# A change to a kernel

A Trainium2 kernel in Tile for eight cores. Each change is traced through the code before it is run; then its result is given, and at the end why.

## The inputs

From the reference program:

~~~python
kernel_name = 'mk_adaln_d1_jaxref_r8_7ec6e3'
~~~

The reference program's inputs, by name, type and shape, before any split over the cores:

~~~text
L0_attn_hidden_states: bfloat16 [4, 1024, 256]
L0_attn_W_qkv: bfloat16 [256, 8192]
L0_attn_W_z: bfloat16 [256, 4096]
L0_attn_W_b: bfloat16 [256, 32]
L0_attn_W_a: bfloat16 [256, 32]
L0_attn_conv_w: bfloat16 [8192, 4]
L0_attn_conv_b: bfloat16 [8192]
L0_attn_dt_bias: bfloat16 [32]
L0_attn_A_log: bfloat16 [32]
L0_attn_norm_gamma: bfloat16 [128]
L0_attn_W_out: bfloat16 [4096, 256]
L0_ffn_w_gate_up: bfloat16 [2048, 256]
L0_ffn_w_down: bfloat16 [256, 1024]
L0_c: bfloat16 [4, 256]
L0_wmod: bfloat16 [256, 1536]
~~~

## The kernel

This version passes the check below. Parts that the changes do not touch are left out, as marked.

~~~python
import concourse.bass as bass
from concourse import mybir
from concourse.libnrt import PhysicalAddress
from concourse.kernels.custom_comms.operand import DstId, remote_transfer
from concourse.kernels.custom_comms.subchip_allgather import NODE, plan
BF = mybir.dt.bfloat16
F32 = mybir.dt.float32
A = mybir.AluOpType
F = mybir.ActivationFunctionType
BIG = 30000.0
NH = 16
NC = 8
def input_shard_spec():
    b = ("core_a", "core_b")
    return {
        "L0_attn_hidden_states": (b, None, None),
        "L0_c": (b, None),
        "L0_attn_W_z": (None, "hbm"),
        "L0_attn_W_b": (None, "hbm"),
        "L0_attn_W_a": (None, "hbm"),
        "L0_attn_W_out": ("hbm", None),
        "L0_attn_dt_bias": ("hbm",),
        "L0_attn_A_log": ("hbm",),
    }
def kernel(tc, ins, outs):
    nc = tc.nc
    V, S, G, T, D = nc.vector, nc.scalar, nc.gpsimd, nc.tensor, nc.sync
# ... lines 28 to 30 left out
    part_d = nc.dram_tensor("part_d", [1024, 256], BF)
    import contextlib
    with contextlib.ExitStack() as es:
        pool = lambda name, bufs=1, **k: es.enter_context(tc.tile_pool(name=name, bufs=bufs, **k))
# ... lines 35 to 38 left out
        PSN = {"x": 3, "b": 2, "y": 2}
        def psum(tag, dt=F32, cols=512):
            return ps.tile([128, cols], dt, name=tag, tag=tag, bufs=PSN[tag])
        nwp = pool("nw")
        I32 = mybir.dt.int32
        def rsqrt(out, x, n, tag="f"):
            t = nwp.tile([128, 32], I32, name="nw_t" + tag, bufs=1)
            u = nwp.tile([128, 32], F32, name="nw_u" + tag, bufs=1)
            V.tensor_scalar(t[:, 0:n], x.bitcast(I32), 1, None, A.logical_shift_right)
            V.tensor_scalar(t[:, 0:n], t[:, 0:n], -1.0, 1597463007.0, A.mult, A.add)
            y = t[:, 0:n].bitcast(F32)
            for it in range(3):
                V.tensor_tensor(u[:, 0:n], y, y, A.mult)
                V.scalar_tensor_tensor(u[:, 0:n], u[:, 0:n], -0.5, x, A.mult, A.mult)
                V.scalar_tensor_tensor(out if it == 2 else y, u[:, 0:n], 1.5, y, A.add, A.mult)
        def weave(*items):
            live = [[g, float(n), 0, bg] for g, n, bg in [(i + (False,))[:3] for i in items]]
            while any(not l[3] for l in live):
                l = min(live, key=lambda l: (l[2] + 1) / l[1])
                try:
                    next(l[0])
                    l[2] += 1
                except StopIteration:
                    live.remove(l)
        def chain(*gens):
            for g in gens:
                yield from g
        ident = cp.tile([128, 128], BF, name="ident")
        ident_f = cp.tile([128, 128], F32, name="ident_f")
        ones_b = cp.tile([128, 128], BF, name="ones_b")
        mask_big = cp.tile([128, 128], BF, name="mask_big")
        cbv = cp.tile([128, 128], BF, name="cbv")
        onehot = lambda c: ident[:, c:c + 1].to_broadcast([128, 128])
        TT = [cp.tile([128, NH, 128], BF, name=f"TT{i}") for i in range(2)]
        WS = [cp.tile([128, NH, 128], BF, name=f"W{i}") for i in range(2)]
        mask16 = cp.tile([128, 4, 16], BF, name="mask16")
        Y0 = [cp.tile([128, 8, 4, 32], BF, name=f"Y0_{i}") for i in range(2)]
        Yd = [cp.tile([128, 576], BF, name=f"Yd_{i}") for i in range(2)]
        Y2d = cp.tile([128, 576], BF, name="Y2d")
        rnP = cp.tile([128, 128], F32, name="rnP")
        rstP = cp.tile([128, 128], F32, name="rstP")
        ssb = ps.tile([128, 512], F32, name="ssb", tag="ss", bufs=1)
        d2s = [dr.tile([2, 64, 32, 32], BF, name=f"d2_{i}") for i in range(2)]
        e_d = [dr.tile([128, NH, 128], BF, name=f"e_d{n}") for n in range(NC)]
        cT = cp.tile([128, 2], BF, name="cT")
        wqk = cp.tile([128, 2, 2048], BF, name="wqk")
        wv = cp.tile([128, 2, 2048], BF, name="wv")
        wz = cp.tile([128, 2, 2048], BF, name="wz")
        wout = cp.tile([128, NH, 256], BF, name="wout")
        cwf = cp.tile([128, 32, 4], F32, name="cwf")
        cbqf = cp.tile([128, 16], F32, name="cbqf")
        hT = cp.tile([128, 2, 1027], BF, name="hT")
        modc = cp.tile([128, 4, 2], F32, name="modc")
        gbB = cp.tile([128, 256], BF, name="gbB")
        gaB = cp.tile([128, 256], F32, name="gaB")
        tails = cp.tile([128, 32, 3], BF, name="tails")
        diag = cp.tile([128, 64, 128], BF, name="diag")
        diagv = cp.tile([128, 64, 128], BF, name="diagv")
        gamC = cp.tile([128, 128], F32, name="gamC")
        dj = cp.tile([128, 128], BF, name="dj")
        neG = cp.tile([128, 128], F32, name="neG")
        rows_d = dr.tile([128, 4, 2, 128], BF, name="rows_d")
        expg_d = dr.tile([128, 128], BF, name="expg_d")
        es2 = es
        stg = es2.enter_context(tc.tile_pool(name="stg", bufs=2))
        QK, VT, AT, PT, RQ, D2, OG, OB = {}, {}, {}, {}, {}, {}, {}, {}
        def proj_raw(w, t, t0, s):
            cp_ = V.tensor_copy if s == 0 and w is wv else S.copy
            dst = stg.tile([128, 2, 259], BF, name="raw", bufs=4)
            pr = psum("y")
# ... lines 109 to 118 left out
        def proj_qk(s, gt=None):
            qk = stg.tile([128, 16, 256], BF, name="qk", bufs=3)
# ... lines 121 to 123 left out
            pnS = stg.tile([128, 2, 16], F32, name="pnS", bufs=1)
            def raw(t):
                raws[t] = proj_raw(wqk, t, 0, s)
                if s == 0:
                    for i in range(8):
                        V.tensor_scalar(diag[:, 4 * t + i, :], ident[:], cwf[:, t + i // 4, i % 4:i % 4 + 1], None, A.mult)
            def conv(t):
                pc = pcs[t] = psum("b" if s == 0 else "y")
                for j in range(2):
                    for i in range(4):
                        T.matmul(pc[:, 256 * j:256 * j + 256], lhsT=diag[:, 4 * (t + j) + i, :], rhs=raws[t][:, j, 3 - i:259 - i], start=(i == 0), stop=(i == 3))
            def act(t):
                for j in range(2):
                    S.activation(qk[:, t + j, :], pcs[t][:, 256 * j:256 * j + 256], F.Silu, bias=cbqf[:, t + j:t + j + 1])
            def norm(t):
                sq = stg.tile([128, 2, 256], BF, name="sqk", bufs=1)
                V.tensor_tensor(sq[:], qk[:, t:t + 2, :], qk[:, t:t + 2, :], A.mult)
                pn = psum("y")
                for cc in range(2):
                    for j in range(2):
                        c0 = cc * 2 + j
                        T.matmul(pn[:, c0:c0 + 1], lhsT=sq[:, j, cc * 128:cc * 128 + 128], rhs=ones_b[:, 0:1], start=True, stop=True)
                V.tensor_copy(pnS[:, :, t:t + 2], pn[:, 0:4].rearrange("p (a b) -> p a b", a=2))
            if s == 0:
                ops = dict(r=raw, c=conv, a=act, n=norm, g=lambda t: next(gt))
                for o in "r0 r2 r4 g g r6 c0 a0 c2 g r8 a2 c4 n0 r10 a4 c6 n2 g r12 a6 c8 n4 r14 a8 c10 n6 a10 c12 n8 a12 c14 n10 a14 n12 n14 g".split():
                    ops[o[0]](int(o[1:] or 0))
                    yield
            else:
                for t in range(0, 24, 2):
                    if t < 16:
# ... lines 155 to 163 left out
            rn0 = stg.tile([128, 2, 16], F32, name="rn0", bufs=1)
            rn1 = stg.tile([128, 2, 16], F32, name="rn1", bufs=1)
            rq = stg.tile([128, 2, 2, 8], F32, name="rq", bufs=3)
            RQ[s] = rq
            pn = pnS
            V.tensor_scalar(rn0[:, :, 0:8], pn[:, :, 0:8], 128.0, 128e-6, A.mult, A.add)
            V.tensor_scalar(rn0[:, :, 8:16], pn[:, :, 8:16], 1e-6, None, A.add)
            rsqrt(rn1[:].rearrange("p a b -> p (a b)"), rn0[:].rearrange("p a b -> p (a b)"), 32, "q")
            V.tensor_copy(rq[:, 0, :, :], rn1[:, :, 0:8])
# ... lines 173 to 177 left out
            rT = stg.tile([128, 128], BF, name="rT", bufs=1)
            V.tensor_copy(rT[:], prt)
            yield
            for cc in range(2):
                for t in range(0, 8, 4):
                    pb = psum("y")
                    for j in range(4):
                        T.matmul(pb[:, j * 128:j * 128 + 128], lhsT=onehot(cc * 8 + t + j), rhs=rT[:], start=True, stop=True)
                    kk = qk[:, 8 + t:12 + t, cc * 128:cc * 128 + 128]
                    V.tensor_tensor(kk, kk, pb[:].rearrange("p (a b) -> p a b", a=4), A.mult)
                    yield
        with tc.tile_pool(name="setup", bufs=1) as sp:
            cbq = sp.tile([128, 16], BF, name="cbq")
            ones_f = sp.tile([128, 128], F32, name="ones_f")
            upper_f = sp.tile([128, 128], F32, name="upper_f")
            upper = sp.tile([128, 128], BF, name="upper")
            mask_t = sp.tile([128, 64], F32, name="mask_t")
            mask_u = sp.tile([128, 64], F32, name="mask_u")
            wab = sp.tile([128, 2, 32], BF, name="wab")
            cwq = sp.tile([128, 32, 4], BF, name="cwq")
            gam = sp.tile([128, 1], BF, name="gam")
            gamf = sp.tile([128, 1], F32, name="gamf")
            dtb = sp.tile([128, NH], BF, name="dtb")
            alb = sp.tile([128, NH], BF, name="alb")
            wmod = sp.tile([128, 2, 1536], BF, name="wmod")
            xt = sp.tile([128, 8, 256], BF, name="xt")
            seta = stg.tile([128, 16, 256], BF, name="qk", bufs=3)[:].rearrange("p a (b c) -> p (a b) c", b=2)
            SETS = [(seta[:, 0:16, :], seta[:, 16:32, :]),
                    tuple(stg.tile([128, NH, 128], BF, name="pP", bufs=4)[:] for _ in range(2))]
            zt = stg.tile([128, NH, 128], BF, name="at", bufs=2)
            G.memset(zt[:], 0.0)
            z_d = dr.tile([128, NH, 128], BF, name="z_d")
            D.dma_start(out=cT[:], in_=c_d[0:1, :].rearrange("o (k p) -> p (o k)", p=128))
            S.dma_start(out=xt[:], in_=x_d[0, :, :].rearrange("(t p) d -> p t d", p=128))
            D.dma_start(out=wmod[:], in_=ins["L0_wmod"][:, :].rearrange("(k p) n -> p k n", p=128))
            for j in range(2):
                D.dma_start(out=wqk[:, :, 1024 * j:1024 * j + 1024],
                            in_=wqkv[:, bass.ds(half * 1024 + 2048 * j, 1024)].rearrange("(k p) n -> p k n", p=128))
                D.dma_start(out=cwq[:, 8 * j:8 * j + 8, :],
                            in_=cw[bass.ds(half * 1024 + 2048 * j, 1024), :].rearrange("(t p) k -> p t k", p=128))
                D.dma_start(out=cbq[:, 8 * j:8 * j + 8],
                            in_=cb[bass.ds(half * 1024 + 2048 * j, 1024)].rearrange("(t p) -> p t", p=128))
            S.dma_start(out=wab[:, :, 0:16], in_=ins["L0_attn_W_a"][:, :].rearrange("(k p) n -> p k n", p=128))
            S.dma_start(out=wab[:, :, 16:32], in_=ins["L0_attn_W_b"][:, :].rearrange("(k p) n -> p k n", p=128))
            S.dma_start(out=dtb[:], in_=ins["L0_attn_dt_bias"][:].unsqueeze(0).to_broadcast([128, NH]))
            S.dma_start(out=alb[:], in_=ins["L0_attn_A_log"][:].unsqueeze(0).to_broadcast([128, NH]))
            S.dma_start(out=gam[:], in_=ins["L0_attn_norm_gamma"][:].unsqueeze(1))
            D.dma_start(out=cwq[:, 16:32, :], in_=cw[bass.ds(half * 2048 + 4096, 2048), :].rearrange("(t p) k -> p t k", p=128))
            D.dma_start(out=wv[:], in_=wqkv[:, bass.ds(half * 2048 + 4096, 2048)].rearrange("(k p) n -> p k n", p=128))
            D.dma_start(out=wout[:], in_=ins["L0_attn_W_out"][:, :].rearrange("(h p) n -> p h n", p=128))
            D.dma_start(out=z_d[:, :, :], in_=zt[:])
            D.dma_start(out=wz[:], in_=ins["L0_attn_W_z"][:, :].rearrange("(k p) n -> p k n", p=128))
            for t in (*TT, *WS):
                D.dma_start(out=t[:], in_=z_d[:, :, :])
            for t in d2s:
                D.dma_start(out=t[:, :, :, :].rearrange("w (a b) c d -> (w a) (b c d)", a=64), in_=zt[:].rearrange("p a b -> p (a b)")[:, 0:1024])
            G.memset(ones_f[:], 1.0)
            G.affine_select(out=ident_f[:], in_=ones_f[:], pattern=[[-1, 128]], compare_op=A.is_equal, fill=0.0, base=0, channel_multiplier=1)
            G.affine_select(out=upper_f[:], in_=ones_f[:], pattern=[[1, 128]], compare_op=A.is_ge, fill=0.0, base=0, channel_multiplier=-1)
            G.affine_select(out=mask_t[:], in_=ones_f[:, 0:64], pattern=[[-32, 4], [0, 16]], compare_op=A.is_ge, fill=0.0, base=-16, channel_multiplier=1)
            G.affine_select(out=mask_u[:], in_=mask_t[:], pattern=[[32, 4], [0, 16]], compare_op=A.is_ge, fill=0.0, base=31, channel_multiplier=-1)
            G.tensor_copy(mask16[:].rearrange("p a b -> p (a b)"), mask_u[:])
            for t in (tails, rnP, rstP, *Y0, *Yd, Y2d):
                G.memset(t[:], 0.0)
            V.tensor_copy(ident[:], ident_f[:])
            V.tensor_copy(upper[:], upper_f[:])
            V.memset(ones_b[:], 1.0)
            V.memset(hT[:, :, 0:3], 0.0)
            V.memset(cbv[:], 0.0)
            D.dma_start(out=cbv[0:16, :], in_=cb[bass.ds(half * 2048 + 4096, 2048)].rearrange("(h c) -> h c", c=128))
            V.tensor_scalar(mask_big[:], upper[:], BIG, -BIG, A.mult, A.add)
            sc = sp.tile([128, 2], BF, name="sc")
            S.activation(sc[:], cT[:], F.Silu)
            eA = sp.tile([128, NH], F32, name="eA")
            S.activation(eA[:], alb[:], F.Exp)
            scb = sp.tile([128, 2, 128], BF, name="scb")
            V.tensor_copy(scb[:], sc[:].unsqueeze(2).to_broadcast([128, 2, 128]))
            st = sp.tile([128, 8, 6], F32, name="st")
            mv = sp.tile([128, 8, 2], F32, name="mv")
            rs = sp.tile([128, 8], F32, name="rs")
            rs0 = sp.tile([128, 8], F32, name="rs0")
            for t in range(8):
                V.bn_stats(st[:, t, :], xt[:, t, :])
                V.bn_aggr(mv[:, t, :], st[:, t, :])
            V.tensor_scalar(rs0[:], mv[:, :, 1], 1e-5, None, A.add)
            rsqrt(rs[:], rs0[:], 8)
            pm = psum("x")
            for m, blk in enumerate((0, 1, 3, 4)):
                for k2 in range(2):
                    col = m * 2 + k2
                    for k in range(2):
                        T.matmul(pm[:, col:col + 1], lhsT=wmod[:, k, blk * 256 + k2 * 128: blk * 256 + k2 * 128 + 128], rhs=sc[:, k:k + 1],
                                 start=(k == 0), stop=(k == 1))
            V.tensor_copy(modc[:].rearrange("p a b -> p (a b)"), pm[:, 0:8])
            V.tensor_scalar(modc[:, 1, :], modc[:, 1, :], 1.0, None, A.add)
            V.tensor_scalar(modc[:, 3, :], modc[:, 3, :], 1.0, None, A.add)
            xn = sp.tile([128, 8, 256], BF, name="xn")
            for g in range(2):
                for t in range(4 * g, 4 * g + 4):
                    V.tensor_scalar(xn[:, t, :], xt[:, t, :], mv[:, t, 0:1], rs[:, t:t + 1], A.subtract, A.mult)
                for k in range(2):
                    pt = psum("x", BF, 1024)
                    for t in range(4):
                        T.transpose(pt[:, t * 128:t * 128 + 128], xn[:, 4 * g + t, k * 128:k * 128 + 128], ident[:])
                    S.activation(hT[:, k, 3 + g * 512:3 + g * 512 + 512], pt[:, 0:512], F.Identity,
                                 scale=modc[:, 1, k:k + 1], bias=modc[:, 0, k:k + 1])
# ... lines 284 to 286 left out
            def gates():
# ... lines 288 to 292 left out
                ab = sp.tile([128, 8, 32], F32, name="ab")
                V.tensor_tensor(ab[:, :, 0:16], pab[:, 0:256].rearrange("p (c n) -> p c n", c=8)[:, :, 0:16],
                                dtb[:].unsqueeze(1).to_broadcast([128, 8, 16]), A.add)
                V.tensor_scalar(ab[:, :, 16:32], pab[:, 0:256].rearrange("p (c n) -> p c n", c=8)[:, :, 16:32], -1.0, None, A.mult)
                yield
                ax = sp.tile([128, 8, 32], F32, name="ax")
# ... lines 299 to 301 left out
                V.scalar_tensor_tensor(ab[:].rearrange("p a b -> p (a b)"), ab[:].rearrange("p a b -> p (a b)"), 0.0,
                                       ax[:].rearrange("p a b -> p (a b)"), A.max, A.add)
                gg = sp.tile([128, 8, NH], F32, name="gg")
                V.tensor_tensor(gg[:], ab[:, :, 0:16], eA[:].unsqueeze(1).to_broadcast([128, 8, NH]), A.mult)
# ... lines 306 to 308 left out
                pG = psum("x")
                T.matmul(pG[:, 0:128], lhsT=upper_f[:], rhs=gg2, start=True, stop=True)
                T.matmul(pG[:, 128:256], lhsT=ones_f[:], rhs=gg2, start=True, stop=True)
                Gt = sp.tile([128, 128], F32, name="Gt")
                Ct = sp.tile([128, 128], F32, name="Ct")
                lb = sp.tile([128, 8, NH], F32, name="lb")
# ... lines 315 to 317 left out
                djf = sp.tile([128, 2, 128], F32, name="djf")
                V.tensor_copy(djf[:, 0, :], pG[:, 128:256])
                V.tensor_tensor(djf[:, 1, :], djf[:, 0, :], Ct[:], A.add)
                pT = psum("x")
                T.transpose(pT[:, 0:128], Gt[:], ident_f[:])
                T.transpose(pT[:, 128:256], Ct[:], ident_f[:])
                gT = sp.tile([128, 128], F32, name="gT")
                V.tensor_copy(gT[:], pT[:, 0:128])
                rows = sp.tile([128, 4, 2, 128], BF, name="rows")
# ... lines 327 to 335 left out
                        T.matmul(pg[:, m * 256:m * 256 + 256], lhsT=scb[:, k, :], rhs=wmod[:, k, blk * 256:blk * 256 + 256],
                                 start=(k == 0), stop=(k == 1))
                g0 = sp.tile([128, 512], F32, name="g0")
                g1 = sp.tile([128, 512], F32, name="g1")
                V.tensor_copy(g0[:], pg[:])
                V.tensor_scalar(g1[:], g0[:], 0.0, 2.0, A.is_ge, A.mult)
                V.scalar_tensor_tensor(g0[:], g0[:], -1.0, g0[:], A.mult, A.max)
                V.tensor_scalar(g0[:], g0[:], 0.25, None, A.max)
                V.scalar_tensor_tensor(g1[:], g1[:], -1.0, g0[:], A.add, A.mult)
                V.tensor_copy(gbB[:], g1[:, 256:512])
                V.tensor_copy(gamf[:], gam[:])
                V.tensor_copy(gaB[:], g1[:, 0:256])
                V.tensor_scalar(gamf[:], gamf[:], 0.5, None, A.mult)
                V.tensor_scalar(wout[:], wout[:], gamf[:], None, A.mult)
                for t in range(16):
                    G.tensor_tensor(diagv[:, 4 * t:4 * t + 4, :], ident[:].unsqueeze(1).to_broadcast([128, 4, 128]),
                                    cwf[:, 16 + t, :].unsqueeze(2).to_broadcast([128, 4, 128]), A.mult)
                yield
                S.activation(gamC[:], djf[:, 0, :], F.Exp)
                S.activation(dj[:], djf[:, 1, :], F.Exp)
                S.activation(neG[:], Gt[:], F.Exp)
                V.tensor_scalar(neG[:], neG[:], -1.0, None, A.mult)
                expg = sp.tile([128, 128], BF, name="expg")
                S.activation(expg[:], gT[:], F.Exp)
                D.dma_start(out=expg_d[:, :], in_=expg[:])
                yield
            with tc.manual_schedule(engines={mybir.EngineType.Activation, mybir.EngineType.PE}):
                weave((proj_qk(0, gates()), 60))
        w1 = es2.enter_context(tc.tile_pool(name="w1", bufs=2))
        So = w1.tile([128, NH, 128], BF, name="Sst", bufs=1)
        EE = {}
        def load_rows(ns):
            for n in ns:
                b = 32 * (n % 4)
                for w in range(2):
                    D.dma_start(out=SETS[n // 4][w][b:b + 4, :, :], in_=rows_d[n * NH:n * NH + NH, :, w, :].rearrange("h r t -> r h t"))
        def decay(ns):
            for n in ns:
                el, er = SETS[n // 4]
                b = slice(32 * (n % 4), 32 * (n % 4) + 4)
                if n < 2:
                    et = EE[n] = w1.tile([128, NH, 128], BF, name="ee", bufs=2)
                for g in range(4):
                    hs = slice(4 * g, 4 * g + 4)
                    pe = psum("x")
                    p4 = pe[:].rearrange("p (a b) -> p a b", a=4)
                    mb = mask_big[:].unsqueeze(1).to_broadcast([128, 4, 128])
                    if n < 2:
                        T.matmul(p4, lhsT=ident[:], rhs=mb, start=True, stop=False)
                    for j in range(4):
                        T.matmul(pe[:, j * 128:j * 128 + 128], lhsT=el[b, 4 * g + j, :], rhs=er[b, 4 * g + j, :], start=(n >= 2), stop=(n >= 2 or j == 3))
                    if n >= 2:
                        V.tensor_tensor(p4, p4, mb, A.add)
                    if n < 2:
                        S.activation(et[:, hs, :].rearrange("p a b -> p (a b)"), pe[:], F.Exp)
                    else:
                        eg = w1.tile([128, 4, 128], BF, name="og", bufs=6)
                        S.activation(eg[:].rearrange("p a b -> p (a b)"), pe[:], F.Exp)
                        G.dma_start(out=e_d[n][:, hs, :], in_=eg[:])
                    yield
        def proj_v(s):
            if s not in VT:
                VT[s] = [stg.tile([128, NH, 128], BF, name="vt", bufs=3) for _ in range(2)]
            vt = VT[s]
            rv = {}
            def conv(q, cc):
                pv = psum("y")
                for j in range(4):
                    r = rv[2 * q + j // 2]
                    T.matmul(pv[:, j * 128:j * 128 + 128], lhsT=onehot(4 * q + j), rhs=cbv[:], start=True, stop=False)
                    for i in range(4):
                        c0 = 3 + cc * 128 - i
                        T.matmul(pv[:, j * 128:j * 128 + 128], lhsT=r[:, j % 2, c0:c0 + 128], rhs=diagv[:, 16 * q + 4 * j + i, :],
                                 start=False, stop=(i == 3))
                S.activation(vt[cc][:, 4 * q:4 * q + 4, :].rearrange("p a b -> p (a b)"), pv[:], F.Silu)
            for q in range(5):
                for u in range(2):
                    if q < 4:
                        rv[2 * q + u] = proj_raw(wv, 4 * q + 2 * u, 16, s)
                        yield
                    if q > 0:
                        conv(q - 1, u)
                        yield
        def prep(n):
            s, cc = n // 2, n % 2
            if n >= 2:
                EE[n] = w1.tile([128, NH, 128], BF, name="ee", bufs=2)
                D.dma_start(out=EE[n][:], in_=e_d[n][:, :, :])
            tk = slice(cc * 128, cc * 128 + 128)
            qk = QK[s]
            at = stg.tile([128, NH, 128], BF, name="at", bufs=2)
            pP = stg.tile([128, NH, 128], BF, name="pP", bufs=4)
            AT[n], PT[n] = at, pP
            ee = EE[n]
            for g in range(4):
                pk = psum("b")
                for w in range(2):
                    for j in range(2):
                        kh = 2 * g + j
                        T.matmul(pk[:, (2 * w + j) * 128:(2 * w + j) * 128 + 128], lhsT=qk[:, 8 + kh, tk], rhs=qk[:, 8 * (1 - w) + kh, tk], start=True, stop=True)
                kks = w1.tile([128, 2, 2, 128], BF, name="kks", bufs=2)
                S.copy(kks[:].rearrange("p a b c -> p (a b c)"), pk[:])
                e4 = ee[:, 4 * g:4 * g + 4, :].rearrange("p (a b) c -> p a b c", b=2)
                for w, dst in ((0, at), (1, pP)):
                    V.tensor_tensor(dst[:, 4 * g:4 * g + 4, :].rearrange("p (a b) c -> p a b c", b=2),
                                    kks[:, w, :, :].unsqueeze(2).to_broadcast([128, 2, 2, 128]), e4, A.mult)
                yield
        def inv(n):
            E = V if n < 2 else G
            d1 = drp.tile([64, 32, 32], BF, name="d1")
            for r in range(4):
                D.dma_start(out=d1[16 * r:16 * r + 16, :, :].rearrange("h j i -> j h i"), in_=AT[n][32 * r:32 * r + 32, :, 32 * r:32 * r + 32])
            a16 = w1.tile([128, 16, 16], BF, name="a16", bufs=2)
            t16 = w1.tile([128, 16, 16], F32, name="t16", bufs=2)
            tmp = w1.tile([128, 16, 16], BF, name="tmp16", bufs=2)
            o16 = w1.tile([128, 2, 16, 16], BF, name="o16", bufs=2)
            for u in range(2):
                us = slice(16 * u, 16 * u + 16)
                D.dma_start(out=a16[64 * u:64 * u + 64, :, :], in_=d1[:, us, us])
            E.memset(t16[:], 0.0)
            E.memset(t16[:].rearrange("p a b -> p (a b)")[:, ::17], 1.0)
            yield
            for j in range(15):
                m = 15 - j
                E.tensor_tensor(tmp[:, :m, :j + 1], a16[:, j, j + 1:].unsqueeze(2).to_broadcast([128, m, j + 1]),
                                t16[:, j:j + 1, :j + 1].to_broadcast([128, m, j + 1]), A.mult)
                E.tensor_tensor(t16[:, j + 1:, :j + 1], t16[:, j + 1:, :j + 1], tmp[:, :m, :j + 1], A.subtract)
                yield
            for w in range(2):
                E.tensor_copy(o16[:, w, :, :], t16[:] if w == 0 else t16[:].rearrange("p a b -> p b a"))
                for u in range(2):
                    us = slice(16 * u, 16 * u + 16)
                    D.dma_start(out=d2s[n % 2][w, :, us, us], in_=o16[64 * u:64 * u + 64, w, :, :])
            yield
        def merge(n):
            tt, at, W, d2 = TT[n % 2], AT[n], WS[n % 2], d2s[n % 2]
            b = [slice(32 * r, 32 * r + 32) for r in range(4)]
            G.memset(W[b[1], :, 0:32], 0.0)
            for w, dst in ((0, W), (1, tt)):
                for r in range(4):
                    (G if w == 1 and n < 2 else D).dma_start(out=dst[b[r], :, b[r]], in_=d2[w, 16 * r:16 * r + 16, :, :].rearrange("h i c -> i h c"))
            yield
            MM = lambda out, lhsT, rhs: T.matmul(out, lhsT=lhsT, rhs=rhs, start=True, stop=True)
            for step in range(6):
                for g8 in range(2):
                    half_step(step, g8, tt, at, W, MM)
                    yield
        def half_step(step, g8, tt, at, W, MM):
# ... lines 484 to 530 left out
            elif step == 4:
                p4 = psum("b")
                v4 = p4[:].rearrange("p (h c) -> p h c", h=8)
                for i, h in enumerate(hd):
                    MM(v4[:, i, :], at[:, h, :], W[:, h, 0:64])
                S.copy(y2v[64:128, :, :], v4[64:128, :, :])
            else:
                p5 = psum("b")
                v5 = p5[:].rearrange("p (h c) -> p h c", h=8)
# ... lines 540 to 542 left out
        def seq(n):
            s, cc = n // 2, n % 2
            tk = slice(cc * 128, cc * 128 + 128)
            tt, qk, vt, pP = TT[cc], QK[s], VT[s][cc], PT[n]
            ogs = OG[n] = {}
            ktok = w1.tile([128, 8, 128], BF, name="ktok", bufs=1)
            if n < NC - 1:
                pt = psum("x", BF, 1024)
                for kh in range(8):
                    T.transpose(pt[:, kh * 128:kh * 128 + 128], qk[:, 8 + kh, tk], ident[:])
                S.copy(ktok[:].rearrange("p a b -> p (a b)"), pt[:])
            bbs, qgs, kds, rrs, uus, tzs = {}, {}, {}, {}, {}, {}
            def st0(q):
                kv = slice(2 * q, 2 * q + 2)
                if n < NC - 1:
                    kd = w1.tile([128, 4, 128], BF, name="kd", bufs=2)
# ... lines 559 to 564 left out
                if q % 2 == 0:
                    bbs[q // 2] = w1.tile([128, 8, 128], BF, name="bb", bufs=2)
                    D.dma_start(out=bbs[q // 2][:], in_=expg_d[n * NH + 4 * q:n * NH + 4 * q + 8, :].unsqueeze(0).to_broadcast([128, 8, 128]))
                b4 = bbs[q // 2][:, 4 * (q % 2):4 * (q % 2) + 4, :].rearrange("p (a b) c -> p a b c", b=2)
                qg = qgs[q] = w1.tile([128, 4, 128], BF, name="qg", bufs=2)
                V.tensor_tensor(qg[:].rearrange("p (a b) c -> p a b c", b=2),
                                qk[:, 2 * q:2 * q + 2, tk].unsqueeze(2).to_broadcast([128, 2, 2, 128]), b4, A.mult)
            def st1(q):
                if n == 0:
                    return
                p1 = psum("x")
                for j in range(4):
                    T.matmul(p1[:, j * 128:j * 128 + 128], lhsT=qk[:, 8 + 2 * q + j // 2, tk], rhs=So[:, 4 * q + j, :], start=True, stop=True)
                rr = rrs[q] = w1.tile([128, 4, 128], BF, name="rr", bufs=2)
                for j in range(4):
                    h = 4 * q + j
                    V.scalar_tensor_tensor(rr[:, j, :], p1[:, j * 128:j * 128 + 128], neG[:, n * NH + h:n * NH + h + 1], vt[:, h, :], A.mult, A.add)
            def stz(q):
                pz = psum("x")
                for j in range(4):
                    h = 4 * q + j
                    for k in range(2):
                        T.matmul(pz[:, j * 128:j * 128 + 128], lhsT=wz[:, k, h * 128:h * 128 + 128],
                                 rhs=hT[:, k, 3 + n * 128:3 + n * 128 + 128], start=(k == 0), stop=(k == 1))
                tz = tzs[q] = w1.tile([128, 4, 128], BF, name="tz", bufs=1)
                S.activation(tz[:].rearrange("p a b -> p (a b)"), pz[:], F.Tanh, scale=0.5)
            def st2(q):
                p2 = psum("x")
                for j in range(4):
                    T.matmul(p2[:, j * 128:j * 128 + 128], lhsT=tt[:, 4 * q + j, :],
                             rhs=rrs[q][:, j, :] if n > 0 else vt[:, 4 * q + j, :], start=True, stop=True)
                uu = uus[q] = w1.tile([128, 4, 128], BF, name="uu", bufs=2)
                S.copy(uu[:].rearrange("p a b -> p (a b)"), p2[:])
            def st3(q):
                hs = slice(4 * q, 4 * q + 4)
                uu = uus[q]
                p4 = psum("x")
                for j in range(4):
                    h = 4 * q + j
                    if n > 0:
                        T.matmul(p4[:, j * 128:j * 128 + 128], lhsT=So[:, h, :], rhs=qgs[q][:, j, :], start=True, stop=False)
                    T.matmul(p4[:, j * 128:j * 128 + 128], lhsT=uu[:, j, :], rhs=pP[:, h, :], start=(n == 0), stop=True)
                sq = w1.tile([128, 4, 128], BF, name="osq", bufs=1)
                S.activation(sq[:].rearrange("p a b -> p (a b)"), p4[:], F.Square)
                og = ogs[q] = w1.tile([128, 4, 128], BF, name="og", bufs=6)
                V.scalar_tensor_tensor(og[:].rearrange("p a b -> p (a b)"), tzs[q][:].rearrange("p a b -> p (a b)"), 1.0, p4[:], A.add, A.mult)
                if n < NC - 1:
                    p3 = psum("x")
                    for j in range(4):
                        T.matmul(p3[:, j * 128:j * 128 + 128], lhsT=kds[q][:, j, :], rhs=uu[:, j, :], start=True, stop=True)
                    if n > 0:
                        for j in range(4):
                            h = 4 * q + j
                            V.scalar_tensor_tensor(So[:, h, :], So[:, h, :], gamC[:, n * NH + h:n * NH + h + 1], p3[:, j * 128:j * 128 + 128], A.mult, A.add)
                    else:
                        V.tensor_copy(So[:, hs, :].rearrange("p a b -> p (a b)"), p3[:])
                return sq
            def st4(q, sq):
                for j in range(4):
                    c0 = (n % 2) * 16 + 4 * q + j
                    T.matmul(ssb[:, c0:c0 + 1], lhsT=sq[:, j, :], rhs=ones_b[:, 0:1], start=True, stop=True)
            st0(0)
            yield
# ... lines 628 to 643 left out
        def fin(n):
            rq, og = RQ[n // 2], OG[n]
            cc = n % 2
            rst0 = w1.tile([128, 8, 2], F32, name="rst0", bufs=1)
            c0 = cc * 16
            V.tensor_tensor(rst0[:], ssb[:, c0:c0 + 16].rearrange("p (a b) -> p a b", b=2), rq[:, 1, cc, :].unsqueeze(2).to_broadcast([128, 8, 2]), A.mult)
            r2 = rst0[:].rearrange("p a b -> p (a b)")
            V.tensor_scalar(r2, r2, 1.0 / 128, 1e-6, A.mult, A.add)
            rst1 = w1.tile([128, 8, 2], F32, name="rst1", bufs=1)
            rsqrt(rst1[:].rearrange("p a b -> p (a b)"), r2, 16)
# ... lines 654 to 657 left out
            rT = w1.tile([128, 128], BF, name="rT", bufs=1)
            V.tensor_copy(rT[:], prt)
            d3 = drp.tile([16, 128], BF, name="d3")
# ... lines 661 to 663 left out
            rb = w1.tile([128, NH, 128], BF, name="ee", bufs=2)
# ... lines 665 to 671 left out
            ob = w1.tile([128, 256], BF, name="ob", bufs=1)
# ... lines 673 to 687 left out
        wguT = wqk
        def ffn_weights():
            D.dma_start(out=wnat, in_=ins["L0_ffn_w_gate_up"][:, :].rearrange("(t p) d -> p t d", p=128))
            D.dma_start(out=wdn, in_=ins["L0_ffn_w_down"][:, :].rearrange("(k p) n -> p k n", p=128))
            yield
            for i in range(0, 16, 4):
                pt = psum("y", BF, 1024)
                for k in range(2):
                    for j in range(4):
                        T.transpose(pt[:, (4 * k + j) * 128:(4 * k + j) * 128 + 128], wnat[:, i + j, k * 128:k * 128 + 128], ident[:])
                S.copy(wguT[:, :, i * 128:i * 128 + 512], pt[:].rearrange("p (k n) -> p k n", k=2))
                yield
            for i in range(0, 8, 4):
                pt = psum("y", BF, 1024)
                for j in range(4):
                    for k in range(2):
                        T.transpose(pt[:, (2 * j + k) * 128:(2 * j + k) * 128 + 128], wdn[:, k, (i + j) * 128:(i + j) * 128 + 128], ident[:])
                V.tensor_tensor(wdT[:, i:i + 4, :], pt[:].rearrange("p (i d) -> p i d", i=4), gbB[:].unsqueeze(1).to_broadcast([128, 4, 256]), A.mult)
                yield
        chip = [list(range(8))]
        same = plan(2, 0) == plan(2, 1)
        def exchange(dst, pairs):
            with tc.collective(replica_groups=chip, shared_outs=[dst], sems=2) as cc:
                passed = cc.remote_sem_update_broadcast(cc.sems[1]).ins
                for arm in tc.SwitchCoreId([mybir.EngineType.Pool], n=NODE if same else 4 * NODE):
                    me = plan(2, arm.node_id_4 & 1)[arm.pa.phys]
                    to = me.writes[1 - me.rank]
                    pa = PhysicalAddress.from_phys(to.dst)
                    for d, src in pairs:
                        cc.remote_dma_fused([remote_transfer(dst_ids=[DstId(rid=pa.rid, pnc=pa.pnc)], dma_engine_mask=to.engines,
                                                             remote_sem=cc.sems[0].sem, src=src(me.rank), dst=d)])
                cc.wait_inc(cc.sems[0], 8 * len(pairs), acquire=[dst])
                cc.wait_inc(cc.sems[1], passed.remote_sem_inc(), acquire=[dst])
        def ffn(i0, ni, recv):
            N = 128 * ni
            if ni == 3:
                for i in range(3):
                    D.dma_start(out=own[:, i, :], in_=part_d[bass.ds(half * 128 + i * 256, 128), :])
            else:
                for c in range(2):
                    D.dma_start(out=own[64 * c:64 * c + 64, 3, :], in_=part_d[bass.ds(half * 64 + 768 + 128 * c, 64), :])
            st = w1.tile([128, 3, 6], F32, name="st2", bufs=1)
            mv = w1.tile([128, 3, 2], F32, name="mv2", bufs=1)
            rs = w1.tile([128, 3], F32, name="rs2", bufs=1)
            rs0 = w1.tile([128, 3], F32, name="rs02", bufs=1)
            for i in range(ni):
                V.tensor_tensor(x1[:, i0 + i, :], xh[:, i0 + i, :], own[:, i0 + i, :], A.add)
            for i in range(ni):
                V.tensor_tensor(x1[:, i0 + i, :], x1[:, i0 + i, :], recv[:, i, :], A.add)
                V.bn_stats(st[:, i, :], x1[:, i0 + i, :])
                V.bn_aggr(mv[:, i, :], st[:, i, :])
            yield
            V.tensor_scalar(rs0[:, 0:ni], mv[:, 0:ni, 1], 1e-5, None, A.add)
            rsqrt(rs[:, 0:ni], rs0[:, 0:ni], ni)
            for i in range(ni):
                V.tensor_scalar(xn2[:, i0 + i, :], x1[:, i0 + i, :], mv[:, i, 0:1], rs[:, i:i + 1], A.subtract, A.mult)
            yield
            for k in range(2):
                pt = psum("b", BF, 1024)
                for i in range(ni):
                    T.transpose(pt[:, i * 128:i * 128 + 128], xn2[:, i0 + i, k * 128:k * 128 + 128], ident[:])
                V.tensor_scalar(h2T[:, k, i0 * 128:i0 * 128 + N], pt[:, 0:N], modc[:, 3, k:k + 1], modc[:, 2, k:k + 1], A.mult, A.add)
            yield
            hv = hh[:, i0 * 1024:i0 * 1024 + 8 * N].rearrange("p (i n) -> p i n", i=8)
            step = 2 if ni == 1 else 1
            for i in range(0, 8, step):
                pgu = [psum("y"), psum("y")]
                for u in range(2):
                    for j in range(step):
                        c0 = u * 1024 + (i + j) * 128
                        for k in range(2):
                            T.matmul(pgu[u][:, j * N:j * N + N], lhsT=wguT[:, k, c0:c0 + 128], rhs=h2T[:, k, i0 * 128:i0 * 128 + N], start=(k == 0), stop=(k == 1))
                sg = sgs[:, (i // step) % 2, 0:step * N]
                S.activation(sg, pgu[0][:, 0:step * N], F.Silu)
                V.tensor_tensor(hv[:, i:i + step, :].rearrange("p a b -> p (a b)"), sg, pgu[1][:, 0:step * N], A.mult)
                yield
            for i in range(ni):
                pf = psum("b")
                for j in range(8):
                    T.matmul(pf[:, 0:256], lhsT=hv[:, j, i * 128:i * 128 + 128], rhs=wdT[:, j, :], start=(j == 0), stop=(j == 7))
                V.tensor_tensor(xn2[:, i0 + i, :], x1[:, i0 + i, :], pf[:, 0:256], A.add)
                yield
        def gather(dst, src, i0, ni):
            with tc.collective(replica_groups=chip, shared_outs=[dst], sems=1) as cc:
                inc = cc.remote_dma_broadcast_einops(dst, src, remote_sem=cc.sems[0], repeat="R p f -> S p R f")
                cc.wait_inc(cc.sems[0], inc, acquire=[dst])
            for r in range(8):
                q = D if r % 2 else S
                if ni == 3:
                    o = outs[0][r // 2, :, :].rearrange("(i h p) d -> h p i d", h=2, p=128)[r % 2, :, 0:3, :]
                    q.dma_start(out=o, in_=dst[:, r, :].rearrange("p (i d) -> p i d", i=3))
            if ni == 1:
                for h in range(2):
                    for c in range(2):
                        t0 = 768 + 128 * c + 64 * h
                        (D if c else S).dma_start(out=outs[0][:, t0:t0 + 64, :].rearrange("b p d -> p b d"), in_=dst[64 * c:64 * c + 64, h:8:2, :])
        R1 = view(diagv, 54, 60).rearrange("p (i d) -> p i d", i=3)
        R2 = view(diagv, 60, 62).rearrange("p (i d) -> p i d", i=1)
        def hp(g, off=1200):
            while True:
                with tc.high_priority(offset=off):
                    try:
                        next(g)
                    except StopIteration:
                        return
                yield
        EN = mybir.EngineType
        with tc.manual_schedule(engines={EN.Activation, EN.PE}):
            load_rows(range(4))
            load_rows(range(4, 8))
            weave((hp(decay((0, 1))), 8))
            pv0 = proj_v(0)
            for _ in range(3):
                next(pv0)
            weave((hp(prep(0)), 4))
            i0 = hp(inv(0))
            next(i0)
            weave((hp(prep(1)), 4))
            i1 = hp(inv(1))
            next(i1)
            weave((chain(i0, i1), 30), (chain(pv0, proj_qk(1)), 44))
            weave((decay(range(2, 8)), 24))
        weave((hp(merge(0)), 13))
        Cs = [proj_qk(2), proj_v(1), proj_qk(3), proj_v(2), ffn_weights(), proj_v(3)]
        pv = part_d[:, :].rearrange("(i h p) d -> h p i d", h=2, p=128)
        for n in range(NC):
            sq = hp(seq(n), 2500)
            items = [(sq, 18)]
            if n < NC - 1:
                items.append((hp(merge(n + 1)), 13))
            if n < NC - 2:
                items += [(hp(chain(prep(n + 2), inv(n + 2))), 30), (Cs[n], 30)]
            if n == 6:
                for i in range(3):
                    D.dma_start(out=xh[:, i, :], in_=x_d[0, bass.ds(half * 128 + i * 256, 128), :])
                for c in range(2):
                    D.dma_start(out=xh[64 * c:64 * c + 64, 3, :], in_=x_d[0, bass.ds(half * 64 + 768 + 128 * c, 64), :])
                weave((fin(5), 10), *[i + (True,) for i in items])
                exchange(R1, [(R1, lambda rank: pv[1 - rank, :, 0:3, :])])
                f1 = ffn(0, 3, R1)
                weave(*items, (f1, 40, True))
            elif n == 7:
                weave(*items, (fin(6), 10), (f1, 18))
            else:
                weave(*items, *([(fin(n - 1), 10)] if n else []))
        g1 = view(diag, 0, 48).rearrange("p (r f) -> p r f", r=8)
        gather(g1, view(diagv, 24, 30), 0, 3)
        weave((fin(7), 1))
        hf = lambda rank: slice(64 - 64 * rank, 128 - 64 * rank)
        exchange(R2, [(R2[0:64, 0, :], lambda rank: part_d[832 - 64 * rank:896 - 64 * rank, :]),
                      (R2[64:128, 0, :], lambda rank: part_d[960 - 64 * rank:1024 - 64 * rank, :])])
        weave((ffn(3, 1, R2), 1))
        g2 = wz[:, 0, :].rearrange("p (r f) -> p r f", r=8)
        gather(g2, view(diagv, 30, 32), 3, 1)
~~~

## The check

Each version is built for the chip and then run in the instruction-level simulator with its race detector on. The run must end, and the outputs must be finite and agree with the reference within bounds. A version can fail by a data race, a semaphore race, a deadlock, NaN or inf, wrong values, a read of memory that it has not written, or a refusal by the build. The simulator fills memory that was never written with NaN and refuses most reads of bytes that still belong to an earlier tile. Tile gives a tile its slot at its first write; tiles of one tag take their slots in the order in which the code first writes them, while other ready work may be reordered; a deadlock over slots is found when the kernel is built.

## Change 1, to the kernel above

~~~diff
--- before.py
+++ after.py
@@ -227,10 +227,6 @@
             D.dma_start(out=wout[:], in_=ins["L0_attn_W_out"][:, :].rearrange("(h p) n -> p h n", p=128))
             D.dma_start(out=z_d[:, :, :], in_=zt[:])
             D.dma_start(out=wz[:], in_=ins["L0_attn_W_z"][:, :].rearrange("(k p) n -> p k n", p=128))
-            for t in (*TT, *WS):
-                D.dma_start(out=t[:], in_=z_d[:, :, :])
-            for t in d2s:
-                D.dma_start(out=t[:, :, :, :].rearrange("w (a b) c d -> (w a) (b c d)", a=64), in_=zt[:].rearrange("p a b -> p (a b)")[:, 0:1024])
             G.memset(ones_f[:], 1.0)
             G.affine_select(out=ident_f[:], in_=ones_f[:], pattern=[[-1, 128]], compare_op=A.is_equal, fill=0.0, base=0, channel_multiplier=1)
             G.affine_select(out=upper_f[:], in_=ones_f[:], pattern=[[1, 128]], compare_op=A.is_ge, fill=0.0, base=0, channel_multiplier=-1)
@@ -380,12 +376,9 @@
                     pe = psum("x")
                     p4 = pe[:].rearrange("p (a b) -> p a b", a=4)
                     mb = mask_big[:].unsqueeze(1).to_broadcast([128, 4, 128])
-                    if n < 2:
-                        T.matmul(p4, lhsT=ident[:], rhs=mb, start=True, stop=False)
                     for j in range(4):
-                        T.matmul(pe[:, j * 128:j * 128 + 128], lhsT=el[b, 4 * g + j, :], rhs=er[b, 4 * g + j, :], start=(n >= 2), stop=(n >= 2 or j == 3))
-                    if n >= 2:
-                        V.tensor_tensor(p4, p4, mb, A.add)
+                        T.matmul(pe[:, j * 128:j * 128 + 128], lhsT=el[b, 4 * g + j, :], rhs=er[b, 4 * g + j, :], start=True, stop=True)
+                    V.tensor_tensor(p4, p4, mb, A.add)
                     if n < 2:
                         S.activation(et[:, hs, :].rearrange("p a b -> p (a b)"), pe[:], F.Exp)
                     else:
@@ -793,22 +786,25 @@
                 yield
         EN = mybir.EngineType
         with tc.manual_schedule(engines={EN.Activation, EN.PE}):
-            load_rows(range(4))
-            load_rows(range(4, 8))
+            load_rows(range(2))
+            for t in (*TT, *WS):
+                D.dma_start(out=t[:], in_=z_d[:, :, :])
+            for t in d2s:
+                D.dma_start(out=t[:, :, :, :].rearrange("w (a b) c d -> (w a) (b c d)", a=64), in_=zt[:].rearrange("p a b -> p (a b)")[:, 0:1024])
+            load_rows(range(2, 8))
             weave((hp(decay((0, 1))), 8))
+            weave((hp(prep(0)), 4))
             pv0 = proj_v(0)
             for _ in range(3):
                 next(pv0)
-            weave((hp(prep(0)), 4))
             i0 = hp(inv(0))
             next(i0)
             weave((hp(prep(1)), 4))
             i1 = hp(inv(1))
             next(i1)
             weave((chain(i0, i1), 30), (chain(pv0, proj_qk(1)), 44))
-            weave((decay(range(2, 8)), 24))
         weave((hp(merge(0)), 13))
-        Cs = [proj_qk(2), proj_v(1), proj_qk(3), proj_v(2), ffn_weights(), proj_v(3)]
+        Cs = [chain(decay(range(2, 8)), proj_qk(2)), proj_v(1), proj_qk(3), proj_v(2), ffn_weights(), proj_v(3)]
         pv = part_d[:, :].rearrange("(i h p) d -> h p i d", h=2, p=128)
         for n in range(NC):
             sq = hp(seq(n), 2500)
@@ -816,7 +812,7 @@
             if n < NC - 1:
                 items.append((hp(merge(n + 1)), 13))
             if n < NC - 2:
-                items += [(hp(chain(prep(n + 2), inv(n + 2))), 30), (Cs[n], 30)]
+                items += [(hp(chain(prep(n + 2), inv(n + 2))), 30), (Cs[n], 30 if n else 54)]
             if n == 6:
                 for i in range(3):
                     D.dma_start(out=xh[:, i, :], in_=x_d[0, bass.ds(half * 128 + i * 256, 128), :])
~~~

### Trace

1. The hunks, in order.
 - Setup: the zero fills of `TT`, `WS` (from `z_d`) and `d2s` (from `zt`) leave the setup block.
 - `decay`: the matmul of `ident` with `mb` for n < 2 is gone. Every row product now has `start=True, stop=True`, and the V add of `mb` into `p4` runs for all n. This touches PSUM tag "x".
 - Main block: `load_rows(range(2))`, then the fills, then `load_rows(range(2, 8))`. `prep(0)` moves ahead of the three steps of `proj_v(0)`. `weave((decay(range(2, 8)), 24))` is deleted.
 - `Cs[0]` becomes `chain(decay(range(2, 8)), proj_qk(2))`. It touches tags "x" and "og", the tiles in `SETS`, and `e_d[2..7]`.
 - The weight of `Cs[n]` becomes `30 if n else 54`, where 54 = 24 + 30.

2. The moved fills. `z_d` is written by `D.dma_start(out=z_d[:, :, :], in_=zt[:])`, which stays in setup, so the source exists when the fills read it. The first other users of these buffers are `inv(0)`, which stores into `d2s[0]`, and `merge(0)`, which stores into `W` and `tt`. Both come later in the trace, so the tracked dependencies place the zeros first. `zt` is a tile of tag "at" with two slots. `prep(0)` takes the free one, and `prep(1)` takes `zt`'s slot after the `d2s` fill has read it. That fill waits on nothing from `prep(1)`, so there is no cycle here.

3. `decay` for n = 0 and 1. Per g, four matmuls write columns 0..511 of one 2 KiB bank, 128 columns each. Each clears `has_written` bits for the bank, but none accumulates on another, so the cleared bits lose no data (the Trainium skill's PSUM page says that the bits are cleared and not the data). Then `V.tensor_tensor(p4, p4, mb, A.add)` has one PSUM input, one SBUF bf16 input and an fp32 output in PSUM. That meets the limit of one PSUM tensor input and the rule of 4-byte writes. V runs after the four matmuls, and `S.activation` after V, by dependencies on the same tile. The sum equals the accumulated one, mask −30000 or 0 plus the row product. This closes by value as well as by order.

4. `prep(0)` before `pv0`. `prep(0)` reads `EE[0]`, produced by the `weave` one line above, and `QK[0]` from the setup weave. It uses PSUM "b", while `proj_v` uses "y". Nothing in `prep(0)` needs `VT`. No fault.

5. The order of `decay(2..7)` against its readers. The producer of `e_d[n]` is `G.dma_start(out=e_d[n][:, hs, :], in_=eg[:])`, one group of four heads per yield, so four yields fill one n. The consumer is in `prep(n)`: for n ≥ 2, `D.dma_start(out=EE[n][:], in_=e_d[n][:, :, :])`, issued in the first step before any yield, and it reads all 16 heads. Does the weave at n = 0 issue the four groups of `e_d[2]` before `prep(2)` starts? In the previous version all 24 decay steps were traced before the loop.

6. The weave at n = 0 by hand. The items are seq(0) weight 18, merge(1) weight 13, `chain(prep(2), inv(2))` weight 30, and `Cs[0]` weight 54. The key is `(l[2] + 1) / l[1]`.
 - Trip 1: the keys are 0.0556, 0.0769, 0.0333 and 0.0185. `Cs[0]` goes: decay n = 2, g = 0 writes `e_d[2]` heads 0..3.
 - Trip 2: `Cs[0]` now has 2/54 = 0.0370 and prep has 1/30 = 0.0333. `prep(2)` goes. Its first step issues the load of `e_d[2]`, heads 0..15.
 - Trips 3 and 4: `Cs[0]` at 0.0370 writes heads 4..7, then at 3/54 = 0.0556 (seq, listed first, wins the tie).
 Heads 4..15 of `e_d[2]` are therefore written only by instructions traced after the load.

7. Can the scheduler or a dependency repair this? Tile builds dependencies from traced accesses, and a later write to bytes read earlier is a write-after-read. The writes of heads 4..15 are thus held behind the load, on every schedule. `hp` raises priority only and does not add a producer. No other line prefills `e_d`: its only printed writer is in `decay`, and the setup fills touch `z_d`, `TT`, `WS` and `d2s`. The tile `e_d[2]` has only the write of heads 0..3 by then, and the load itself is traced normally. It copies heads 4..15 from DRAM bytes that nothing has written.

8. What follows from that load. In `prep(2)`, groups g = 1..3 multiply `kks` by `e4 = ee[:, 4 * g:4 * g + 4, :]` into `at` and `pP`. With NaN fill, those products are NaN, and they go on to `inv(2)`, `merge(2)` and `seq(2)`. The root is an unwritten read, and the NaN is its consequence.

9. `prep(3)` and later. `prep(3)` is traced in the loop trip n = 1, after the n = 0 weave has run. `Cs[0]` is not a background item, so it has ended with all of `e_d[2..7]` traced. Only n = 2 is affected.

10. Slots of "pP" (four): two belong to `SETS[1]`, one to `prep(0)` and one to `prep(1)`. `prep(2)` writes the fifth tile, and must wait for a release: of a `SETS[1]` tile after its reads in decay n = 4..7, or of `prep(0)`'s tile after its reads in seq(0), all of which are traced later. Does that close a cycle? While it waits, `kks` (two slots) and PSUM "b" (two slots) fill up behind prep's g = 0..3, and merge(1) waits for "b". The remaining decay steps need "x" and "og". The printed parts of seq(0) do not need prep(2) or merge(1), and seq(0) holds at most four of six "og" slots until `fin(0)`. No cycle appears in the printed lines, although parts of `half_step` and `seq` are left out.

11. Slots of "qk" (three): `SETS[0]`, `QK[0]` and `QK[1]`. `QK[2]` is the fourth, first written after decay n = 2 and 3 have read `seta`, because the chain puts decay first. That closes.

12. Weighing. The unwritten read in steps 6 and 7 is certain on every schedule: one group of four is stored before the whole tile is loaded. A slot deadlock through `SETS[1]` and "pP" (step 10) remains possible only through unseen lines, and it would be met at the build. The fault can also be reported as the NaN that it brings. The forecast is that the run fails on the load of `e_d[2]` heads 4..15, which were never written.

Verdict before the run: it reads memory that it has not written, or goes out of bounds (chance of passing: 4 in 100).

### Result

The version produced NaN or inf.

~~~text
concourse.bass_interp.WorkerFailure: Worker process crashed during simulation: 1 (exit code 1), 2 (exit code 1), 3 (exit code 1), 4 (exit code 1), 5 (exit code 1), 6 (exit code 1), 7 (exit code 1), 8 (exit code 1)
Worker 1 raised bass_rust.NonfiniteError: e_d2_131 has 196608 nan elements, 75%
(The other workers' errors are in this exception's `raised`, and on stderr.)
~~~

## Trying a fix

Steps 6 and 7 found it: `e_d2` is `e_d[2]`, and 196608 of its 262144 elements are heads 4..15, loaded by `prep(2)` unwritten. A repair must trace decay before `prep(2)`; a leading weave also frees `SETS[1]` for the fifth "pP".

~~~diff
--- before.py
+++ after.py
@@ -805,5 +805,5 @@
             weave((chain(i0, i1), 30), (chain(pv0, proj_qk(1)), 44))
         weave((hp(merge(0)), 13))
-        Cs = [chain(decay(range(2, 8)), proj_qk(2)), proj_v(1), proj_qk(3), proj_v(2), ffn_weights(), proj_v(3)]
+        Cs = [proj_qk(2), proj_v(1), proj_qk(3), proj_v(2), ffn_weights(), proj_v(3)]
         pv = part_d[:, :].rearrange("(i h p) d -> h p i d", h=2, p=128)
         for n in range(NC):
@@ -813,5 +813,7 @@
                 items.append((hp(merge(n + 1)), 13))
             if n < NC - 2:
-                items += [(hp(chain(prep(n + 2), inv(n + 2))), 30), (Cs[n], 30 if n else 54)]
+                items += [(hp(chain(prep(n + 2), inv(n + 2))), 30), (Cs[n], 30)]
+            if n == 0:
+                weave((decay(range(2, 8)), 54), *[i + (True,) for i in items[:2]])
             if n == 6:
                 for i in range(3):
~~~

The new weave ends only when all 24 decay steps are traced, with seq(0) and merge(1) alongside as background items. `prep(2)` then loads a complete `e_d[2]`, and both `SETS` have had their last reads before "pP" or "qk" needs their slots. Seq(0) holds at most four of six "og" slots. The remaining risk is a slot cycle or a fault through the left-out lines of `seq` and `half_step`; it looks small. Chance of passing: 84 in 100.

The patched version passed the check.

The passing run confirms the order: all 24 decay steps are traced before `prep(2)`, so the patch cures the fault in the simulator; the patched version was not run on a chip. The load of `e_d[2]` needed only decay n = 2 ahead of it. The patch gives up weaving decay with `prep(2)` and `inv(2)`, but keeps decay beside seq(0) and merge(1). The weight 30 was not tested alone.

## Why change 1 failed

The deciding rule comes from the code and from Tile's tracking of accesses: trace order sets which write a read sees, and a store traced after a load of the same bytes is held behind that load. Before the change, `weave((decay(range(2, 8)), 24))` stood ahead of the loop, so every store to `e_d[2]` was traced before its load.

On a chip (not run) the same load precedes the same stores, and `prep(2)` multiplies whatever those DRAM bytes held into `at` and `pP`, with no reload, so a chip is harmed too, not merely the checker offended.

The trace in hindsight. Step 6 decided it: one four-head store, then the sixteen-head load, and its keys recount correctly. Step 7 supplied the order of the remaining stores. Both hold. The simulator stopped on the NaN in the DRAM tile itself, ahead of the products in step 8.

The build gave a program, so the slot deadlock over "pP" weighed in step 10 was not found there. That step leaned on left-out parts of `half_step` and `seq`. The patched version traces all of `decay` before `prep(2)`, so that wait on later-traced reads of `SETS[1]` is absent from it.

To carry over. When a producer generator is moved into a weave beside its consumer, step the weights by hand and check that every store whose bytes a read is meant to see is traced before that read, as here the four stores to a DRAM tile before the load of the whole tile.
